# A change to a kernel

A Trainium2 kernel in raw Bass. Each change is traced through the code before it is run; then its result is given, and at the end why.

## The inputs

From the reference program:

~~~python
kernel_name = 'mk_audio_tower_d1_tok_audfeat1024_r4_3d0579'
~~~

The reference program's inputs, by name, type and shape:

~~~text
x: float32 [32, 128, 375]
L0_tok_W: float32 [256, 128]
L0_tok_b: float32 [256]
L0_attn_wq: float32 [256, 256]
L0_attn_bq: float32 [256]
L0_attn_wk: float32 [128, 256]
L0_attn_bk: float32 [128]
L0_attn_wv: float32 [128, 256]
L0_attn_bv: float32 [128]
L0_attn_wo: float32 [256, 256]
L0_attn_bo: float32 [256]
L0_attn_ln_g: float32 [256]
L0_attn_ln_b: float32 [256]
L0_ffn_w_gate: float32 [1024, 256]
L0_ffn_w_up: float32 [1024, 256]
L0_ffn_w_down: float32 [256, 1024]
~~~

## The kernel

This version passes the check below. Parts that the changes do not touch are left out, as marked.

~~~python
import concourse.bass as bass
from concourse import mybir
from contextlib import ExitStack
FP32 = mybir.dt.float32
BF16 = mybir.dt.bfloat16
ALU = mybir.AluOpType
ACT = mybir.ActivationFunctionType
AX = mybir.AxisListType
B, C, T = 32, 128, 375
E = 256
H, HK, D = 16, 8, 16
KV = HK * D
INNER = 1024
P = 125
TILES = T // P
HALVES = E // 128
QUADS = H // 4
STEPS = QUADS * TILES
PARTS = 3
Q_BLOCKS = (0, 0, 0, 1, 1, 2)
K_BLOCKS = (0, 1, 2, 0, 1, 0)
BLOCKS = len(Q_BLOCKS)
Q_RUNS = ((0, 0, 3), (3, 1, 2), (5, 2, 1))
K_RUNS = ((0, 3), (3, 2), (5, 1))
STACK_DMAS = 2
ROWS = BLOCKS * D
SHIFT_ROWS = ROWS + PARTS
HH = H // 2
NJ = INNER // 128
CHUNK = 512
ALPHA = 0.1
LN_EPS = 1e-5
MIN_AMAX = 1e-5
MAX_FACTOR = 127.0 / MIN_AMAX
MAGIC = 12582912.0
VEC = {"tok_b": (0, 256), "ln_g": (256, 512), "ln_b": (512, 768), "bo": (768, 1024), "bv": (1024, 1152)}
WQ, WK, WV, WO, WG, WU, WD = range(7)
SCORES, MAXIMA, PROJECT, EMBED, OUTPUT = 0, 1, 2, 3, -1
USES = [
# ... lines 40 to 59 left out
NAME_AT = {slot: name for slot, name, _ in USES}
STAGE_OF = {name: stage for _, name, stage in USES}
def live(it, stage):
    return not isinstance(it, int) or 0 <= it + stage < B
def clear_semaphores(nc, semaphores):
    with nc.Block() as block:
        @block.sync
        def _(sp):
            for s in semaphores:
                sp.sem_clear(s)
def wait_alone(engine, semaphore, value, passed):
    engine.wait_ge(semaphore, value)
    engine.sem_inc(passed, 1)
def run_iterations(engine, iteration):
    for it in range(-EMBED, 1):
        iteration(it, it % 2)
    with engine.Fori(0, (B - EMBED - 1) // 2) as pair:
        for e in range(2):
            iteration(pair * 2 + (1 + e), (1 + e) % 2)
    for it in range(B - EMBED, B + 1):
        iteration(it, it % 2)
def prepare_weights(nc, ins, w, gu_scratch, down_scratch, sem):
    qkv_t, wo_t, gu_t, down_t, tokw_t, vectors, qk_bias = ins
    with ExitStack() as ctx:
        sb = lambda n, s, d: ctx.enter_context(nc.sbuf_tensor(n, s, d))
        total_ps = ctx.enter_context(nc.psum_tensor("total_ps", [128, CHUNK], FP32))
# ... lines 86 to 136 left out
        def _(pool):
            nc.gpsimd.memset(ones[:, :], 1.0).then_inc(ones_set, 1)
            nc.gpsimd.memset(w.ident[:, :], 0.0).then_inc(ident_zero, 1)
            nc.gpsimd.memset(w.ident16[:, :], 0.0).then_inc(ident_zero, 1)
            nc.gpsimd.memset(w.decay[:, :], 1.0 - ALPHA)
            nc.gpsimd.memset(w.unit_step[:, :], 1.0 / 127.0)
            nc.gpsimd.memset(w.power[:, :], -0.5).then_inc(constants_set, 1)
            pool.wait_ge(ident_zero, 2)
            for m in (w.ident, w.ident16):
                nc.gpsimd.affine_select(out=m[:, :], in_=m[:, :], compare_op=ALU.not_equal, fill=1.0, base=0,
                                        pattern=[[-1, 128]], channel_multiplier=1).then_inc(constants_set, 1)
            pool.wait_ge(constants_set, 3)
        @block.tensor
        def _(pe):
            pe.wait_ge(ones_set, 1)
            pe.wait_ge(sums_ready, 7)
            nc.tensor.matmul(total_ps[:, 0:7], ones[:, :], sums[:, :], start=True, stop=True).then_inc(total_ready, 1)
# ... lines 154 to 168 left out
        def _(dve):
            seen = set()
            for i, src, _, _, load in pieces:
                if load not in seen:
                    seen.add(load)
                    dve.wait_ge(loaded[load], 16)
                if i not in (WU, WD):
                    nc.vector.tensor_reduce(sums[:, i:i + 1], src, axis=AX.XY, op=ALU.add,
                                            apply_absolute_value=True).then_inc(sums_ready, 1)
            dve.wait_ge(halves_ready, 4)
            nc.vector.tensor_tensor(sums[:, WU:WD + 1], half_sums[:, 0:4:2], half_sums[:, 1:4:2], ALU.add)\
                .then_inc(sums_ready, 2)
            dve.wait_ge(total_ready, 1)
# ... lines 182 to 186 left out
            nc.vector.reciprocal(inverse[:, :], w.scale[:, :]).then_inc(vector_step, 1)
            nc.vector.tensor_scalar(w.step[:, :], w.scale[:, :], 1.0 / 127.0, None, ALU.mult)
            dve.wait_ge(vector_step, 2)
            for i in (WG, WU, WD):
                nc.vector.tensor_scalar(src_of[i], src_of[i], inverse[:, i:i + 1], 1.0, ALU.mult, ALU.min)\
                    .then_inc(big_clipped, 1)
                dve.wait_ge(big_clipped, i - WG + 1)
                nc.vector.tensor_scalar(src_of[i], src_of[i], -1.0, MAGIC, ALU.max, ALU.add).then_inc(big_step, 1)
            small = (WQ, WK, WV, WO)
            for i in small:
# ... lines 197 to 199 left out
            for i in small:
                last = nc.vector.tensor_scalar(src_of[i], src_of[i], -1.0, MAGIC, ALU.max, ALU.add)
            last.then_inc(vector_step, 1)
            dve.wait_ge(vector_step, 4)
            for i in small:
                last = nc.vector.tensor_scalar(dst_of[i], src_of[i], -MAGIC, None, ALU.add)
            last.then_inc(vector_step, 1)
            dve.wait_ge(vector_step, 5)
def attention_stage(nc, x, w, resid, resid_sum, k_scratch, q_scratch, shift_scratch, sem):
    with ExitStack() as ctx:
        sb = lambda n, s, d: ctx.enter_context(nc.sbuf_tensor(n, s, d))
        vec = lambda n: w.vec[:, VEC[n][0]:VEC[n][1]]
        scores_ps = ctx.enter_context(nc.psum_tensor("scores_ps", [128, 2, 2, CHUNK], FP32))
        maxima_ps = ctx.enter_context(nc.psum_tensor("maxima_ps", [128, 2, CHUNK], FP32))
        heads_ps = ctx.enter_context(nc.psum_tensor("heads_ps", [128, CHUNK], FP32))
        work_ps = ctx.enter_context(nc.psum_tensor("work_ps", [128, CHUNK], FP32))
# ... lines 216 to 259 left out
        passed = sem("passed")
# ... lines 261 to 294 left out
        H_STEPS, A_STEPS, SPLIT_STEPS, SHIFT_STEPS = 2, 4, 4, 5
        SAVE_COUNT = 16 * len(Q_RUNS)
        tile_cols = lambda t: slice(P * t, P * (t + 1))
        def resid_tiles(b):
            return resid[:, bass.ds(b * TILES, TILES), :]
        def resid_tile(b, t, n=1):
            return resid[:, bass.ds(b * TILES + t, n), :]
        @block.sync
        def _(sp):
            def store_shift(half, b):
                wait_alone(sp, emptied[f"shift{half}"], b + 1, passed)
                if not isinstance(b, int) or b > 0:
                    wait_alone(sp, shift_loaded[half], b * 16, passed)
                sp.dma_start(shift_scratch[half], shift_t[half][:, :]).then_inc(shift_saved[half], 16)
            def load_shift(half, b, parity):
                wait_alone(sp, shift_saved[half], b * 16 + 16, passed)
                sp.dma_start(q_stack[parity][ROWS:SHIFT_ROWS, HH * half:HH * (half + 1), :],
                             shift_scratch[half].rearrange("(p h) n -> p h n", p=PARTS)).then_inc(shift_loaded[half], 16)
            def save_keys(b, parity):
                wait_alone(sp, split_step[0], b * SPLIT_STEPS + SPLIT_STEPS, passed)
                if not isinstance(b, int) or b > 1:
                    for half in range(2):
                        wait_alone(sp, stack_loaded[half], (b - 1) * (STACK_DMAS * 16), passed)
                for at, n in K_RUNS:
                    sp.dma_start(k_scratch[parity, at:at + n].rearrange("r d h n -> (d h) r n"), parts[:, 0, 0:n, :])\
                        .then_inc(parts_saved[0], 16)
            def save_queries(half, b, parity):
                wait_alone(sp, split_step[1 + half], b * SPLIT_STEPS + SPLIT_STEPS, passed)
                if not isinstance(b, int) or b > 1:
                    wait_alone(sp, stack_loaded[half], (b - 1) * (STACK_DMAS * 16), passed)
                for at, part, repeats in Q_RUNS:
                    sp.dma_start(q_scratch[parity, half, at:at + repeats].rearrange("r c n -> c r n"),
                                 parts[:, 1 + half, part, :].unsqueeze(1).broadcast_to((128, repeats, T)))\
                        .then_inc(parts_saved[1 + half], 16)
            def load_stack(half, b, parity):
                wait_alone(sp, parts_saved[0], (b + 1) * SAVE_COUNT, passed)
                wait_alone(sp, parts_saved[1 + half], (b + 1) * SAVE_COUNT, passed)
                heads, pairs = slice(HH * half, HH * (half + 1)), slice(HK // 2 * half, HK // 2 * (half + 1))
                sp.dma_start(q_stack[parity][0:ROWS, heads, :].rearrange("r h n -> r (h n)"),
                             q_scratch[parity, half].rearrange("r (d h) n -> (r d) (h n)", d=D)).then_inc(stack_loaded[half], 16)
                sp.dma_start(k_stack[parity][0:ROWS, pairs, :].rearrange("r h n -> r (h n)"),
                             k_scratch[parity, :, :, pairs, :].rearrange("r d h n -> (r d) (h n)")).then_inc(stack_loaded[half], 16)
# ... lines 337 to 364 left out
            def work_bank_free(name, it):
                order = [u[1] for u in USES]
                at = order.index(name)
                for back in range(1, len(order) + 1):
                    earlier = order[(at - back) % len(order)]
                    b = it - (1 if back > at else 0)
                    if live(b, STAGE_OF[earlier]):
                        pe.wait_ge(emptied[earlier], b + STAGE_OF[earlier] + 1)
                        return
            def turn(dst, src, ident):
                return nc.tensor.transpose(dst, src, ident)
# ... lines 376 to 423 left out
            def slot(i, it):
                if i in NAME_AT and live(it, STAGE_OF[NAME_AT[i]]):
                    work(NAME_AT[i], it)
# ... lines 427 to 495 left out
        def _(act):
            def exps(n, k, s):
                act.wait_ge(scores_ready[n], s * 2 + (k + 1))
                nc.scalar.activation(probs[:, n % TILES, 2 * k:2 * k + 2, :], scores_ps[0:P, k, :, 0:T], ACT.Exp,
                                     scale=float(D) ** -0.5).then_inc(probs_ready[n], 1)
            def copy_heads(q, b):
                act.wait_ge(heads_done[q], b + 1)
                if q == 0 and (not isinstance(b, int) or b > 0):
                    act.wait_ge(filled["back2"], b)
                nc.scalar.activation(heads_sb[:, q, :], heads_ps[:, 0:T], ACT.Copy).then_inc(heads_copied[q], 1)
            def empty(name, it):
                b = it + STAGE_OF[name]
                later = not isinstance(b, int) or b > 0
                act.wait_ge(filled[name], b + 1)
                if name in ("x0", "x1"):
# ... lines 511 to 513 left out
                elif name.startswith("qkv"):
                    t = int(name[3])
                    if t == 0:
                        if later:
                            act.wait_ge(v_scaled, b)
                    ins = nc.scalar.activation(qkv_tokens[:, t, :], work_ps[0:P, :], ACT.Copy, scale=token_scale[:, 0, t:t + 1])
                elif name in ("kT", "q0T", "q1T"):
                    i = ("kT", "q0T", "q1T").index(name)
                    if later:
                        act.wait_ge(split_step[i], b * SPLIT_STEPS)
                    ins = nc.scalar.activation(channels[:, i, :], work_ps[:, 0:T], ACT.Identity,
                                               bias=w.qk_bias[:, i:i + 1], scale=w.scale[:, (WK, WQ, WQ)[i]:(WK, WQ, WQ)[i] + 1])
                else:
                    half = int(name[5])
                    if later:
                        act.wait_ge(shift_saved[half], b * 16)
                    ins = nc.scalar.activation(
# ... lines 531 to 533 left out
            def centre(tiles, src, dst, negmean, done):
                for t in tiles:
                    nc.scalar.activation(dst(t), src(t), ACT.Identity, bias=negmean[:, t:t + 1]).then_inc(done, 1)
            def squares(tiles, src, out, junk, done):
                for t in tiles:
                    nc.scalar.activation(junk[:, t, :], src[:, t, :], ACT.Square, accum_out=out[:, t:t + 1])\
                        .then_inc(done, 1)
            def centre_heads(t, o):
                act.wait_ge(a_stat, o * TILES + t + 1)
                centre([t], lambda t: attn[:, t, :], lambda t: attn[:, t, :], a_negmean, a_centred_ready)
            def square_heads(t, o):
                act.wait_ge(a_centred_ready, o * TILES + t + 1)
                squares([t], attn, a_squares, square_junk[0], a_squares_ready)
            def centre_tokens(t, d):
                if t == 0:
                    wait_alone(act, h_stat, d + 1, passed)
                    if not isinstance(d, int) or d > 0:
                        wait_alone(act, filled["x1"], d, passed)
                centre([t], lambda t: resid_tile(d, t).rearrange("p a e -> p (a e)"),
                       lambda t: h_centred[:, t, :], h_negmean, h_centred_ready)
            def square_tokens(t, d):
                act.wait_ge(h_centred_ready, d * TILES + t + 1)
                squares([t], h_centred, h_squares, square_junk[1], h_squares_ready)
            def square_affine(t, o):
                if t == 0:
                    act.wait_ge(a_affine, o + 1)
                squares([t], attn, u_squares, square_junk[0], u_squares_ready)
# ... lines 561 to 573 left out
            def do_extras(n, k, it):
                for work, which, stage in extras.get((n, k), ()):
                    if live(it, stage):
                        work(which, it + stage)
            def slot(i, it):
                name = NAME_AT.get(i)
                if name and not name.startswith(("tok", "back", "wo")) and live(it, STAGE_OF[name]):
                    empty(name, it)
            def iteration(it, parity):
                for n in range(STEPS):
                    slot(2 * n, it)
                    if live(it, SCORES):
                        exps(n, 0, it + SCORES)
                    do_extras(n, 0, it)
                    slot(2 * n + 1, it)
                    if live(it, SCORES):
                        exps(n, 1, it + SCORES)
                    do_extras(n, 1, it)
            run_iterations(act, iteration)
        @block.vector
        def _(dve):
# ... lines 595 to 597 left out
            def maximum(n, u, m):
                q, t = divmod(n, TILES)
                if n % (STEPS // 2) == 0 and u == 0 and (not isinstance(m, int) or m > 0):
                    dve.wait_ge(shift_step[n // (STEPS // 2)], m * SHIFT_STEPS)
                dve.wait_ge(max_ready[n // 2], m * 8 + (4 * (n % 2) + u + 1))
                head = 4 * q + u
                nc.vector.tensor_reduce(maxima[:, t, head:head + 1], maxima_ps[0:P, u % 2, 0:T], axis=AX.X, op=ALU.max)\
                    .then_inc(max_taken[n // 2], 1)
            def scan(direction, d):
                decay = w.decay[:, :].broadcast_to((C, T))
                if direction == 0:
                    dve.wait_ge(x_loaded, d * 16 + 16)
                    nc.vector.tensor_scalar(x_ends[:, :], x_sb[:, 0:T:T - 1], 1.0 / ALPHA, None, ALU.mult)\
                        .then_inc(ends_ready, 1)
                    if not isinstance(d, int) or d > 0:
# ... lines 613 to 615 left out
                    nc.vector.tensor_tensor_scan(average[:, :], decay, x_sb[:, :], initial=x_ends[:, 0:1],
                                                 op0=ALU.mult, op1=ALU.add).then_inc(scanned, 1)
                else:
                    nc.vector.tensor_tensor_scan(backward[:, :][:, ::-1], decay, x_sb[:, :][:, ::-1],
                                                 initial=x_ends[:, 1:2], op0=ALU.mult, op1=ALU.add).then_inc(scanned, 1)
            def embed(name, d):
                if name == "tok01" and (not isinstance(d, int) or d > 0):
                    dve.wait_ge(h_centred_ready, d * TILES)
                dve.wait_ge(filled[name], d + 1)
                for i, t in enumerate((0, 1) if name == "tok01" else (2,)):
                    last = nc.vector.scalar_tensor_tensor(
                        out=resid_tile(d, t).rearrange("p a e -> p (a e)"), in0=work_ps[0:P, E * i:E * (i + 1)],
                        scalar=ALPHA / 2, in1=vec("tok_b"), op0=ALU.mult, op1=ALU.add, accum_out=h_sum[:, t:t + 1])
                last.then_inc(emptied[name], 1)
                if name == "tok2":
                    dve.wait_ge(emptied[name], d + 1)
                    nc.vector.tensor_scalar(h_negmean[:, :], h_sum[:, :], -1.0 / E, None, ALU.mult).then_inc(h_stat, 1)
            def take_heads(t, o):
                name = f"back{t}"
# ... lines 635 to 644 left out
                dve.wait_ge(emptied[name], o + 1)
                nc.vector.tensor_scalar(a_negmean[:, t:t + 1], a_sum[:, t:t + 1], -1.0 / E, None, ALU.mult)\
                    .then_inc(a_stat, 1)
            def project_out(name, o):
                dve.wait_ge(filled[name], o + 1)
                dve.wait_ge(bias_added, o + 1)
                for i, t in enumerate((0, 1) if name == "wo01" else (2,)):
                    tile = resid_tile(o, t).rearrange("p a e -> p (a e)")
                    last = nc.vector.scalar_tensor_tensor(
                        out=tile, in0=work_ps[0:P, E * i:E * (i + 1)], scalar=out_scale[:, 0, t:t + 1],
                        in1=tile, op0=ALU.mult, op1=ALU.add, accum_out=resid_sum[:, bass.ds(o * TILES + t, 1)])
                last.then_inc(emptied[name], 1)
            def largest(t, src, amax, inverse, done, b):
                nc.vector.tensor_reduce(amax[:, t:t + 1], src[:, t, :], axis=AX.X, op=ALU.max,
                                        apply_absolute_value=True).then_inc(done, 1)
                if t == TILES - 1:
                    dve.wait_ge(done, b * (TILES + 1) + TILES)
                    nc.vector.reciprocal(inverse, amax[:, :]).then_inc(done, 1)
            def scale_factors(small, gain, amax, scales, weight_steps, done, b):
                limit, top, inverse, factor = (small[:, small.shape[1] - 4 + i, :] for i in range(4))
                nc.vector.tensor_scalar(limit, gain, MAX_FACTOR, None, ALU.mult).then_inc(done, 1)
                nc.vector.tensor_tensor(top, gain, amax[:, :], ALU.mult).then_inc(done, 1)
                dve.wait_ge(done, b * 4 + 2)
                nc.vector.scalar_tensor_tensor(out=factor, in0=inverse, scalar=127.0, in1=limit,
                                               op0=ALU.mult, op1=ALU.min).then_inc(done, 1)
                n = weight_steps.shape[1]
                nc.vector.scalar_tensor_tensor(
                    out=scales, in0=top.unsqueeze(1).broadcast_to((P, n, TILES)), scalar=MIN_AMAX,
                    in1=weight_steps.unsqueeze(2).broadcast_to((P, n, TILES)), op0=ALU.max, op1=ALU.mult).then_inc(done, 1)
            def slot(i, it):
                name = NAME_AT.get(i)
                if not name or not live(it, STAGE_OF[name]):
                    return
                b = it + STAGE_OF[name]
                if name.startswith("tok"):
                    embed(name, b)
                elif name.startswith("back"):
                    take_heads(int(name[4]), b)
                elif name.startswith("wo"):
                    project_out(name, b)
            def scale_heads(t, o):
                if t == 0:
                    dve.wait_ge(a_step, o * A_STEPS + 2)
                nc.vector.scalar_tensor_tensor(out=attn[:, t, :], in0=attn[:, t, :], scalar=a_small[:, 1, t:t + 1],
                                               in1=vec("ln_g"), op0=ALU.mult, op1=ALU.mult).then_inc(a_multiplied, 1)
            def largest_head(t, o):
                if t == 0:
                    dve.wait_ge(a_affine, o + 1)
                largest(t, attn, u_amax, a_small[:, 6, :], u_amax_ready, o)
            def largest_token(t, d):
                dve.wait_ge(h_centred_ready, d * TILES + t + 1)
                if t == 0 and (not isinstance(d, int) or d > 0):
                    dve.wait_ge(h_scaled, d * 4)
                largest(t, h_centred, h_amax, h_small[:, 4, :], h_amax_ready, d)
            def head_factors(_, o):
                dve.wait_ge(a_step, o * A_STEPS + A_STEPS)
                scale_factors(a_small, a_small[:, 3, :], u_amax, out_scale[:, :, :], w.step[0:P, WO:WO + 1], a_scaled, o)
            def token_factors(_, d):
                dve.wait_ge(h_step, d * H_STEPS + H_STEPS)
                if not isinstance(d, int) or d > 0:
                    dve.wait_ge(emptied["qkv2"], d)
                scale_factors(h_small, h_small[:, 1, :], h_amax, token_scale[:, :, :], w.unit_step[0:P, :], h_scaled, d)
# ... lines 707 to 711 left out
                (6, 0): [(scale_heads, 1, OUTPUT)],
                (7, 1): [(largest_head, 0, OUTPUT), (largest_head, 1, OUTPUT)],
                (7, 3): [(largest_head, 2, OUTPUT), (largest_token, 1, EMBED)],
                (8, 0): [(largest_token, 0, EMBED)],
                (8, 3): [(head_factors, 0, OUTPUT)],
                (10, 0): [(largest_token, 2, EMBED)],
                (10, 1): [(token_factors, 0, EMBED)],
            }
            def iteration(it, parity):
                for n in range(STEPS):
                    slot(2 * n, it)
                    for u in range(4):
                        if u == 2:
                            slot(2 * n + 1, it)
                        if live(it, MAXIMA):
                            maximum(n, u, it + MAXIMA)
                        for work, which, stage in extras.get((n, u), ()):
                            if live(it, stage):
                                work(which, it + stage)
            run_iterations(dve, iteration)
        @block.gpsimd
        def _(pool):
            ts, tt = nc.gpsimd.tensor_scalar, nc.gpsimd.tensor_tensor
            half_power = w.power[:, :]
            for p in range(2):
                nc.gpsimd.memset(k_stack[p][ROWS:SHIFT_ROWS, :, :], 1.0).then_inc(rows_of_ones, 1)
            pool.wait_ge(rows_of_ones, 2)
            def scale_values(m, parity):
                wait_alone(pool, emptied["qkv2"], m + 1, passed)
                if not isinstance(m, int) or m > 1:
                    wait_alone(pool, heads_done[QUADS - 1], m - 1, passed)
                heads = values[parity][:, :, :, 0:D]
                ts(heads, qkv_tokens[:, :, E + KV:E + 2 * KV].rearrange("p t (h d) -> p t h d", d=D),
                   w.scale[0:P, WV:WV + 1], 0.0, ALU.mult, ALU.add).then_inc(v_scaled, 1)
            def add_value_bias(m, parity):
                heads = values[parity][:, :, :, 0:D]
                wait_alone(pool, v_scaled, m + 1, passed)
                tt(heads, heads,
                   vec("bv").rearrange("p (h d) -> p h d", d=D).unsqueeze(1).broadcast_to((P, TILES, HK, D)),
                   ALU.add).then_inc(v_ready, 1)
            def split_shift(half, b):
                step = lambda k: b * SHIFT_STEPS + k
                done = shift_step[half]
                part = lambda i: shift_parts[:, half, :, i, :]
                wait_alone(pool, max_taken[STEPS // 4 - 1 if half == 0 else STEPS // 2 - 1], b * 8 + 8, passed)
                if not isinstance(b, int) or b > 0:
                    wait_alone(pool, filled[f"shift{half}"], b, passed)
                ts(shift_rest[:, :, :], maxima[:, :, HH * half:HH * (half + 1)], -1.0, 0.0, ALU.mult, ALU.add).then_inc(done, 1)
                wait_alone(pool, done, step(1), passed)
                ts(part(0), shift_rest[:, :, :], 1.0, 0.0, ALU.mult, ALU.add).then_inc(done, 1)
                wait_alone(pool, done, step(2), passed)
                tt(shift_rest[:, :, :], shift_rest[:, :, :], part(0), ALU.subtract).then_inc(done, 1)
                wait_alone(pool, done, step(3), passed)
                ts(part(1), shift_rest[:, :, :], 1.0, 0.0, ALU.mult, ALU.add).then_inc(done, 1)
                wait_alone(pool, done, step(4), passed)
                tt(part(2), shift_rest[:, :, :], part(1), ALU.subtract).then_inc(done, 1)
            def split_parts(i, b):
                name = ("kT", "q0T", "q1T")[i]
                step = lambda k: b * SPLIT_STEPS + k
                wait_alone(pool, emptied[name], b + 1, passed)
                if not isinstance(b, int) or b > 0:
                    wait_alone(pool, parts_saved[i], b * SAVE_COUNT, passed)
                ts(parts[:, i, 0, :], channels[:, i, :], 1.0, 0.0, ALU.mult, ALU.add).then_inc(split_step[i], 1)
                wait_alone(pool, split_step[i], step(1), passed)
                tt(channels[:, i, :], channels[:, i, :], parts[:, i, 0, :], ALU.subtract).then_inc(split_step[i], 1)
                wait_alone(pool, split_step[i], step(2), passed)
                ts(parts[:, i, 1, :], channels[:, i, :], 1.0, 0.0, ALU.mult, ALU.add).then_inc(split_step[i], 1)
                wait_alone(pool, split_step[i], step(3), passed)
                tt(parts[:, i, 2, :], channels[:, i, :], parts[:, i, 1, :], ALU.subtract).then_inc(split_step[i], 1)
            def gain_of_tokens(c):
                wait_alone(pool, h_squares_ready, c * TILES + TILES, passed)
                ts(h_small[:, 0, :], h_squares[:, :], (1.0 + LN_EPS) / E, LN_EPS * LN_EPS, ALU.mult, ALU.add)\
                    .then_inc(h_step, 1)
                pool.wait_ge(h_step, c * H_STEPS + 1)
                tt(h_small[:, 1, :], h_small[:, 0, :], half_power, ALU.pow).then_inc(h_step, 1)
            def quantise_tokens(c):
                wait_alone(pool, h_scaled, c * 4 + 4, passed)
                for t in range(TILES):
                    last = ts(h_centred[:, t, :], h_centred[:, t, :], h_small[:, 5, t:t + 1], MAGIC, ALU.mult, ALU.add)
                last.then_inc(h_quantised, 1)
            def gain_of_norm(o):
                wait_alone(pool, a_squares_ready, o * TILES + TILES, passed)
                ts(a_small[:, 0, :], a_squares[:, :], 1.0 / E, LN_EPS, ALU.mult, ALU.add).then_inc(a_step, 1)
                pool.wait_ge(a_step, o * A_STEPS + 1)
                tt(a_small[:, 1, :], a_small[:, 0, :], half_power, ALU.pow).then_inc(a_step, 1)
            def add_norm_bias(o):
                pool.wait_ge(a_multiplied, o * TILES + TILES)
                tt(attn[:, :, :], attn[:, :, :], vec("ln_b").unsqueeze(1).broadcast_to((P, TILES, E)), ALU.add)\
                    .then_inc(a_affine, 1)
            def gain_of_heads(o):
                wait_alone(pool, u_squares_ready, o * TILES + TILES, passed)
                ts(a_small[:, 2, :], u_squares[:, :], 1.0 / E, LN_EPS, ALU.mult, ALU.add).then_inc(a_step, 1)
                pool.wait_ge(a_step, o * A_STEPS + 3)
                tt(a_small[:, 3, :], a_small[:, 2, :], half_power, ALU.pow).then_inc(a_step, 1)
            def quantise_heads(o):
                wait_alone(pool, a_scaled, o * 4 + 4, passed)
                for t in range(TILES):
                    last = ts(attn[:, t, :], attn[:, t, :], a_small[:, 7, t:t + 1], MAGIC, ALU.mult, ALU.add)
                last.then_inc(a_quantised, 1)
            def add_scans(d):
                pool.wait_ge(scanned, d * 2 + 2)
                tt(average[:, :], average[:, :], backward[:, :], ALU.add).then_inc(average_ready, 1)
            def add_bias(o):
                tt(resid_tiles(o), resid_tiles(o), vec("bo").unsqueeze(1).broadcast_to((P, TILES, E)),
                   ALU.add).then_inc(bias_added, 1)
            def iteration(it, parity):
                o, s, m, c, d = it + OUTPUT, it + SCORES, it + MAXIMA, it + PROJECT, it + EMBED
                if live(it, SCORES):
                    split_shift(1, s)
                if live(it, MAXIMA):
                    scale_values(m, 1 - parity)
                    split_parts(2, m)
                    add_value_bias(m, 1 - parity)
                if live(it, EMBED):
                    add_scans(d)
                if live(it, OUTPUT):
                    add_bias(o)
                    gain_of_norm(o)
                if live(it, PROJECT):
                    split_parts(0, c)
                if live(it, OUTPUT):
                    add_norm_bias(o)
                if live(it, MAXIMA):
                    split_shift(0, m)
                if live(it, PROJECT):
                    split_parts(1, c)
                if live(it, OUTPUT):
                    gain_of_heads(o)
                    quantise_heads(o)
                if live(it, EMBED):
                    gain_of_tokens(d)
                    quantise_tokens(d)
            run_iterations(pool, iteration)
def feed_forward_stage(nc, w, resid, resid_sum, gu_scratch, down_scratch, out):
    with ExitStack() as ctx:
        sb = lambda n, s, d: ctx.enter_context(nc.sbuf_tensor(n, s, d))
        semaphores = []
        def sem(name):
            semaphores.append(ctx.enter_context(nc.semaphore(name)))
            return semaphores[-1]
        gate_up_ps = ctx.enter_context(nc.psum_tensor("gate_up_ps", [128, 2, 2, CHUNK], FP32))
        turned_ps = ctx.enter_context(nc.psum_tensor("turned_ps", [128, 2, CHUNK], FP32))
        x_ps = ctx.enter_context(nc.psum_tensor("x_ps", [128, CHUNK], FP32))
        down_ps = ctx.enter_context(nc.psum_tensor("down_ps", [128, CHUNK], FP32))
        gu = sb("f_gu", [128, HALVES, 2 * INNER], BF16)
        down_w = sb("f_down", [128, NJ, E], BF16)
        junk = sb("f_junk", [P, TILES, E], BF16)
        x_negmean = sb("f_x_negmean", [P, B * TILES], FP32)
        x_centred = sb("f_x_centred", [P, TILES, E], FP32)
        x_squares = sb("f_x_squares", [P, TILES], FP32)
        x_amax = sb("f_x_amax", [P, TILES], FP32)
        x_small = sb("f_x_small", [P, 6, TILES], FP32)
        x_ints = sb("f_x_ints", [P, TILES, E], FP32)
        gate_up_scale = [sb(f"f_gate_up_scale{p}", [P, 2, TILES], FP32) for p in range(2)]
        x_ints_t = [sb(f"f_x_ints_t{p}", [128, HALVES, T], BF16) for p in range(2)]
        silu = sb("f_silu", [P, 2, CHUNK], FP32)
        product = sb("f_product", [P, TILES, INNER], FP32)
        product_amax = sb("f_product_amax", [P, TILES], FP32)
        product_small = sb("f_product_small", [P, 2, TILES], FP32)
        down_scale = sb("f_down_scale", [P, TILES], FP32)
        product_ints = sb("f_product_ints", [P, TILES, INNER], FP32)
        product_t = sb("f_product_t", [128, NJ, P], BF16)
        result = [sb(f"f_result{p}", [P, TILES, E], FP32) for p in range(2)]
        weights_loaded = sem("f_weights_loaded")
        passed = sem("f_passed")
        negmean_ready = sem("f_negmean_ready")
        centred_ready = sem("f_centred_ready")
        squares_ready = sem("f_squares_ready")
        amax_ready = sem("f_amax_ready")
        x_step = sem("f_x_step")
        factor_ready = sem("f_factor_ready")
        top_ready = sem("f_top_ready")
        x_quantised = sem("f_x_quantised")
        scales_ready = sem("f_scales_ready")
        x_turned = sem("f_x_turned")
        x_copied = sem("f_x_copied")
        gate_up_ready = sem("f_gate_up_ready")
        silu_ready = sem("f_silu_ready")
        product_ready = sem("f_product_ready")
        product_amax_ready = sem("f_product_amax_ready")
        product_step = sem("f_product_step")
        product_quantised = sem("f_product_quantised")
        turned = sem("f_turned")
        copied = sem("f_copied")
        down_ready = sem("f_down_ready")
        result_ready = sem("f_result_ready")
        saved = [sem(f"f_saved{p}") for p in range(2)]
        clear_semaphores(nc, semaphores)
        block = ctx.enter_context(nc.Block())
        FINISH, GATE, TURN, NORM = -1, 0, 1, 2
        tile_cols = lambda t: slice(P * t, P * (t + 1))
        later = lambda b: not isinstance(b, int) or b > 0
        def resid_tile(b, t):
            return resid[:, bass.ds(b * TILES + t, 1), :].rearrange("p a e -> p (a e)")
        def run(engine, iteration):
            for it in range(-NORM, 1):
                iteration(it, it % 2)
            with engine.Fori(0, (B - NORM - 2) // 2) as pair:
                for e in range(2):
                    iteration(pair * 2 + (1 + e), (1 + e) % 2)
            for it in range(B - NORM - 1, B + 1):
                iteration(it, it % 2)
        def finishing(t, it):
            return (it, 0) if t == 2 else (it - 1, t + 1)
        @block.sync
        def _(sp):
            def iteration(it, parity):
                if live(it, FINISH):
                    b = it + FINISH
                    wait_alone(sp, result_ready, b * TILES + TILES, passed)
                    sp.dma_start(out[bass.ds(b, 1)].rearrange("a (t p) e -> p (a t) e", p=P), result[1 - parity][:, :, :])\
                        .then_inc(saved[1 - parity], 16)
            sp.dma_start(gu[:, :, :], gu_scratch).then_inc(weights_loaded, 16)
            sp.dma_start(down_w[:, :, :], down_scratch).then_inc(weights_loaded, 16)
            run(sp, iteration)
            for p in range(2):
                sp.wait_ge(saved[p], 16 * (B // 2))
        @block.tensor
        def _(pe):
            def gate_up(b, t, c, parity):
                if c == 0 and t == 0:
                    pe.wait_ge(x_copied, b * 2 + 2)
                before = 2 * t + c - 1
                if t > 0 or later(b):
                    pe.wait_ge(silu_ready, b * 6 + before)
                    pe.wait_ge(product_ready, b * 6 + before)
                for which in range(2):
                    for half in range(HALVES):
                        c0 = which * INNER + c * CHUNK
                        last = nc.tensor.matmul(gate_up_ps[0:P, c, which, :], x_ints_t[parity][:, half, tile_cols(t)],
                                                gu[:, half, c0:c0 + CHUNK], start=(half == 0), stop=(half == HALVES - 1))
                last.then_inc(gate_up_ready, 1)
            def turn_product(b, t):
                pe.wait_ge(product_quantised, b * TILES + (t + 1))
                if t > 0 or later(b):
                    pe.wait_ge(copied, b * TILES + t)
                for i in range(2):
                    for j in range(NJ // 2):
                        c0 = 128 * (NJ // 2 * i + j)
                        last = nc.tensor.transpose(turned_ps[:, i, P * j:P * (j + 1)], product_ints[:, t, c0:c0 + 128],
                                                   w.ident[0:P, 0:P])
                last.then_inc(turned, 1)
            def down(b, t):
                pe.wait_ge(copied, b * TILES + (t + 1))
                if t > 0 or later(b):
                    pe.wait_ge(result_ready, b * TILES + t)
                for j in range(NJ):
                    last = nc.tensor.matmul(down_ps[0:P, 0:E], product_t[:, j, :], down_w[:, j, :],
                                            start=(j == 0), stop=(j == NJ - 1))
                last.then_inc(down_ready, 1)
            def turn_x(half, b):
                if half == 0:
                    pe.wait_ge(x_quantised, b + 1)
                    if later(b):
                        pe.wait_ge(x_copied, b * 2)
                else:
                    pe.wait_ge(x_copied, b * 2 + 1)
                for t in range(TILES):
                    last = nc.tensor.transpose(x_ps[:, tile_cols(t)], x_ints[:, t, 128 * half:128 * (half + 1)],
                                               w.ident[0:P, 0:P])
                last.then_inc(x_turned, 1)
            def iteration(it, parity):
                for t in range(TILES):
                    fb, ft = finishing(t, it)
                    if live(fb, 0):
                        turn_product(fb, ft)
                    if t == TILES - 1 and live(it, TURN):
                        turn_x(0, it + TURN)
                    if live(it, GATE):
                        gate_up(it, t, 0, parity)
                    if live(it, GATE):
                        gate_up(it, t, 1, parity)
                    if t == TILES - 1 and live(it, TURN):
                        turn_x(1, it + TURN)
                    if live(fb, 0):
                        down(fb, ft)
            pe.wait_ge(weights_loaded, 32)
            run(pe, iteration)
        @block.scalar
        def _(act):
            def gate(b, t, c, parity):
                act.wait_ge(gate_up_ready, b * 6 + (2 * t + c + 1))
                if c == 0 and t == 0:
                    act.wait_ge(scales_ready, b + 1)
                if t > 0 or later(b):
                    act.wait_ge(product_ready, b * 6 + (2 * t + c - 1))
                nc.scalar.activation(silu[:, c, :], gate_up_ps[0:P, c, 0, :], ACT.Silu,
                                     scale=gate_up_scale[parity][:, 0, t:t + 1]).then_inc(silu_ready, 1)
            def copy_turned(b, t):
                act.wait_ge(turned, b * TILES + (t + 1))
                if t > 0 or later(b):
                    act.wait_ge(down_ready, b * TILES + t)
                nc.scalar.activation(product_t[:, :, :].rearrange("p (i j) n -> p i (j n)", i=2),
                                     turned_ps[:, :, 0:P * NJ // 2], ACT.Copy, bias=-MAGIC).then_inc(copied, 1)
            def copy_x(half, b, parity):
                act.wait_ge(x_turned, b * 2 + (half + 1))
                nc.scalar.activation(x_ints_t[parity][:, half, :], x_ps[:, 0:T], ACT.Copy, bias=-MAGIC)\
                    .then_inc(x_copied, 1)
            def norm(t, b):
                if t == 1:
                    if not later(b):
                        act.wait_ge(negmean_ready, 1)
                    if later(b):
                        wait_alone(act, x_quantised, b, passed)
                    for i in range(TILES):
                        last = nc.scalar.activation(x_centred[:, i, :], resid_tile(b, i), ACT.Identity,
                                                    bias=x_negmean[:, bass.ds(b * TILES + i, 1)])
                    last.then_inc(centred_ready, 1)
                elif t == 2:
                    act.wait_ge(centred_ready, b + 1)
                    for i in range(TILES):
                        last = nc.scalar.activation(junk[:, i, :], x_centred[:, i, :], ACT.Square,
                                                    accum_out=x_squares[:, i:i + 1])
                    last.then_inc(squares_ready, 1)
            def iteration(it, parity):
                for t in range(TILES):
                    fb, ft = finishing(t, it)
                    if live(fb, 0):
                        copy_turned(fb, ft)
                    if t == TILES - 1 and live(it, TURN):
                        copy_x(0, it + TURN, 1 - parity)
                    if live(it, GATE):
                        gate(it, t, 0, parity)
                    if live(it, GATE):
                        gate(it, t, 1, parity)
                    if t == TILES - 1 and live(it, TURN):
                        copy_x(1, it + TURN, 1 - parity)
                    if live(it, NORM):
                        norm(t, it + NORM)
            run(act, iteration)
        @block.vector
        def _(dve):
            def multiply(b, t, c, parity):
                dve.wait_ge(silu_ready, b * 6 + (2 * t + c + 1))
                if c == 0 and t == 0:
                    dve.wait_ge(scales_ready, b + 1)
                if c == 0 and later(b):
                    dve.wait_ge(product_quantised, b * TILES + (t - 2))
                nc.vector.scalar_tensor_tensor(
                    out=product[:, t, CHUNK * c:CHUNK * (c + 1)], in0=gate_up_ps[0:P, c, 1, :],
                    scalar=gate_up_scale[parity][:, 1, t:t + 1], in1=silu[:, c, :], op0=ALU.mult, op1=ALU.mult)\
                    .then_inc(product_ready, 1)
            def largest(b, t):
                dve.wait_ge(product_ready, b * 6 + (2 * t + 2))
                col = slice(t, t + 1)
                nc.vector.tensor_reduce(product_amax[:, col], product[:, t, :], axis=AX.X, op=ALU.max,
                                        apply_absolute_value=True).then_inc(product_amax_ready, 1)
                dve.wait_ge(product_amax_ready, b * TILES + (t + 1))
                nc.vector.reciprocal(product_small[:, 0, col], product_amax[:, col]).then_inc(product_step, 1)
                nc.vector.tensor_scalar(down_scale[:, col], product_amax[:, col], MIN_AMAX, w.step[0:P, WD:WD + 1],
                                        ALU.max, ALU.mult)
                dve.wait_ge(product_step, b * 6 + (2 * t + 1))
                nc.vector.tensor_scalar(product_small[:, 1, col], product_small[:, 0, col], 127.0, MAX_FACTOR,
                                        ALU.mult, ALU.min).then_inc(product_step, 1)
            def finish(b, t, parity):
                dve.wait_ge(down_ready, b * TILES + (t + 1))
                if t == 0 and (not isinstance(b, int) or b > 1):
                    dve.wait_ge(saved[parity], (b - parity) * 8)
                nc.vector.scalar_tensor_tensor(out=result[parity][:, t, :], in0=down_ps[0:P, 0:E], scalar=down_scale[:, t:t + 1],
                                               in1=resid_tile(b, t), op0=ALU.mult, op1=ALU.add).then_inc(result_ready, 1)
            def norm(t, b):
                if t == 1:
                    dve.wait_ge(centred_ready, b + 1)
                    nc.vector.tensor_reduce(x_amax[:, :], x_centred[:, :, :], axis=AX.X, op=ALU.max,
                                            apply_absolute_value=True).then_inc(amax_ready, 1)
                    dve.wait_ge(amax_ready, b * 2 + 1)
                    nc.vector.reciprocal(x_small[:, 4, :], x_amax[:, :]).then_inc(amax_ready, 1)
            def scale_x(b, parity):
                limit, top, inverse, factor = (x_small[:, i, :] for i in range(2, 6))
                gain = x_small[:, 1, :]
                dve.wait_ge(x_step, b * 2 + 2)
                nc.vector.tensor_tensor(top, gain, x_amax[:, :], ALU.mult).then_inc(top_ready, 1)
                nc.vector.tensor_scalar(limit, gain, MAX_FACTOR, None, ALU.mult).then_inc(factor_ready, 1)
                dve.wait_ge(factor_ready, b * 2 + 1)
                nc.vector.scalar_tensor_tensor(out=factor, in0=inverse, scalar=127.0, in1=limit,
                                               op0=ALU.mult, op1=ALU.min).then_inc(factor_ready, 1)
                dve.wait_ge(top_ready, b + 1)
                if not isinstance(b, int) or b > 1:
                    dve.wait_ge(silu_ready, (b - 1) * 6)
                nc.vector.scalar_tensor_tensor(
                    out=gate_up_scale[parity][:, :, :], in0=top.unsqueeze(1).broadcast_to((P, 2, TILES)), scalar=MIN_AMAX,
                    in1=w.step[0:P, WG:WU + 1].unsqueeze(2).broadcast_to((P, 2, TILES)), op0=ALU.max, op1=ALU.mult)\
                    .then_inc(scales_ready, 1)
            nc.vector.tensor_scalar(x_negmean[:, :], resid_sum[:, :], -1.0 / E, None, ALU.mult).then_inc(negmean_ready, 1)
            def iteration(it, parity):
                for t in range(TILES):
                    fb, ft = finishing(t, it)
                    if live(it, GATE):
                        multiply(it, t, 0, parity)
                        multiply(it, t, 1, parity)
                    if live(it, GATE):
                        largest(it, t)
                    if live(fb, 0):
                        finish(fb, ft, parity if t == TILES - 1 else 1 - parity)
                    if live(it, NORM):
                        norm(t, it + NORM)
                    if t == 0 and live(it, TURN):
                        scale_x(it + TURN, 1 - parity)
            run(dve, iteration)
        @block.gpsimd
        def _(pool):
            ts, tt = nc.gpsimd.tensor_scalar, nc.gpsimd.tensor_tensor
            def quantise_product(b, t):
                wait_alone(pool, product_step, b * 6 + (2 * t + 2), passed)
                if later(b):
                    wait_alone(pool, turned, b * TILES + (t - 2), passed)
                ts(product_ints[:, t, :], product[:, t, :], product_small[:, 1, t:t + 1], MAGIC, ALU.mult, ALU.add)\
                    .then_inc(product_quantised, 1)
            def gain_of_x(b):
                wait_alone(pool, squares_ready, b + 1, passed)
                ts(x_small[:, 0, :], x_squares[:, :], 1.0 / E, LN_EPS, ALU.mult, ALU.add).then_inc(x_step, 1)
                pool.wait_ge(x_step, b * 2 + 1)
                tt(x_small[:, 1, :], x_small[:, 0, :], w.power[:, :], ALU.pow).then_inc(x_step, 1)
            def quantise_x(b):
                wait_alone(pool, factor_ready, b * 2 + 2, passed)
                if later(b):
                    wait_alone(pool, x_turned, b * 2, passed)
                for t in range(TILES):
                    last = ts(x_ints[:, t, :], x_centred[:, t, :], x_small[:, 5, t:t + 1], MAGIC, ALU.mult, ALU.add)
                last.then_inc(x_quantised, 1)
            def iteration(it, parity):
                for t in range(TILES):
                    if live(it, GATE):
                        quantise_product(it, t)
                    if t == 0 and live(it, TURN):
                        quantise_x(it + TURN)
                if live(it, NORM):
                    gain_of_x(it + NORM)
            run(pool, iteration)
class Weights:
    pass
def audio_tower_kernel(nc, x, tokw_t, qkv_t, wo_t, gu_t, down_t, vectors, qk_bias, out):
    w = Weights()
    k_scratch = nc.dram_tensor("k_scratch", (2, BLOCKS, D, HK, T), BF16, kind="Internal").ap()
    q_scratch = nc.dram_tensor("q_scratch", (2, 2, BLOCKS, E // 2, T), BF16, kind="Internal").ap()
    shift_scratch = nc.dram_tensor("shift_scratch", (2, PARTS * HH, T), BF16, kind="Internal").ap()
    gu_scratch = nc.dram_tensor("gu_scratch", (128, HALVES, 2 * INNER), BF16, kind="Internal").ap()
    down_scratch = nc.dram_tensor("down_scratch", (128, NJ, E), BF16, kind="Internal").ap()
    with ExitStack() as ctx:
        sb = lambda n, s, d: ctx.enter_context(nc.sbuf_tensor(n, s, d))
        w.qkv = sb("w_qkv", [128, HALVES, E + 2 * KV], BF16)
        w.wo = sb("w_wo", [128, HALVES, E], BF16)
        w.tokw = sb("w_tok", [C, E], FP32)
        w.vec = sb("w_vec", [P, vectors.shape[1]], FP32)
        w.qk_bias = sb("w_qk_bias", [128, 3], FP32)
        w.scale = sb("w_scale", [128, 7], FP32)
        w.step = sb("w_step", [128, 7], FP32)
        w.ident = sb("w_ident", [128, 128], FP32)
        w.ident16 = sb("w_ident16", [128, 128], BF16)
        w.unit_step = sb("w_unit_step", [128, 1], FP32)
        w.decay = sb("w_decay", [C, 1], FP32)
        w.power = sb("w_power", [P, TILES], FP32)
        resid = sb("resid", [P, B * TILES, E], FP32)
        resid_sum = sb("resid_sum", [P, B * TILES], FP32)
        with ExitStack() as first_stages:
            sem = lambda n: first_stages.enter_context(nc.semaphore(n))
            prepare_weights(nc, (qkv_t, wo_t, gu_t, down_t, tokw_t, vectors, qk_bias), w, gu_scratch, down_scratch, sem)
            attention_stage(nc, x, w, resid, resid_sum, k_scratch, q_scratch, shift_scratch, sem)
        feed_forward_stage(nc, w, resid, resid_sum, gu_scratch, down_scratch, out)
def kernel(**inputs):
    import numpy as np
    import concourse.bacc as bacc
    from concourse.bass_utils import run_bass_kernel_spmd
    a = {k: np.asarray(v) for k, v in inputs.items()}
    g = lambda n: a["L0_attn_" + n]
    by_channel = lambda m: m.reshape((-1, HH, D) + m.shape[1:]).swapaxes(1, 2).reshape(m.shape)
    row = lambda *xs: np.ascontiguousarray(np.concatenate(xs)[None, :])
    arrays = {
        "x": np.ascontiguousarray(a["x"]),
        "tokw_t": np.ascontiguousarray(a["L0_tok_W"].T),
        "qkv_t": np.ascontiguousarray(np.concatenate([by_channel(g("wq")), by_channel(g("wk")), g("wv")]).T),
        "wo_t": np.ascontiguousarray(g("wo").T),
        "gu_t": np.ascontiguousarray(np.concatenate([a["L0_ffn_w_gate"], a["L0_ffn_w_up"]]).T),
        "down_t": np.ascontiguousarray(a["L0_ffn_w_down"].T),
        "vectors": row(a["L0_tok_b"], g("ln_g"), g("ln_b"), g("bo"), g("bv")),
        "qk_bias": np.ascontiguousarray(np.concatenate([by_channel(g("bk")), by_channel(g("bq"))]).reshape(3, 128).T),
    }
    nc = bacc.Bacc("TRN2", target_bir_lowering=False, num_devices=1)
    args = [nc.dram_tensor(n, v.shape, mybir.dt.from_np(v.dtype), kind="ExternalInput").ap() for n, v in arrays.items()]
    out = nc.dram_tensor("out", (B, T, E), FP32, kind="ExternalOutput").ap()
    audio_tower_kernel(nc, *args, out)
    result = run_bass_kernel_spmd(nc, [arrays], core_ids=[0])
    return result.results[0]["out"]
~~~

## The check

Each version is built for the chip and then run in the instruction-level simulator with its race detector on. The run must end, and the outputs must be finite and agree with the reference within bounds. A version can fail by a data race, a semaphore race, a deadlock, NaN or inf, wrong values, a read of memory that it has not written, or a refusal by the build. The simulator fills memory that was never written with NaN and refuses most reads of bytes that still belong to an earlier tile.

## Change 1, to the kernel above

~~~diff
--- before.py
+++ after.py
@@ -899,6 +899,7 @@
         clear_semaphores(nc, semaphores)
         block = ctx.enter_context(nc.Block())
         FINISH, GATE, TURN, NORM = -1, 0, 1, 2
+        X_STEPS = 3
         tile_cols = lambda t: slice(P * t, P * (t + 1))
         later = lambda b: not isinstance(b, int) or b > 0
         def resid_tile(b, t):
@@ -1079,12 +1080,11 @@
             def scale_x(b, parity):
                 limit, top, inverse, factor = (x_small[:, i, :] for i in range(2, 6))
                 gain = x_small[:, 1, :]
-                dve.wait_ge(x_step, b * 2 + 2)
-                nc.vector.tensor_tensor(top, gain, x_amax[:, :], ALU.mult).then_inc(top_ready, 1)
-                nc.vector.tensor_scalar(limit, gain, MAX_FACTOR, None, ALU.mult).then_inc(factor_ready, 1)
-                dve.wait_ge(factor_ready, b * 2 + 1)
+                dve.wait_ge(x_step, b * X_STEPS + X_STEPS)
+                dve.wait_ge(amax_ready, b * 2 + 2)
                 nc.vector.scalar_tensor_tensor(out=factor, in0=inverse, scalar=127.0, in1=limit,
                                                op0=ALU.mult, op1=ALU.min).then_inc(factor_ready, 1)
+                nc.vector.tensor_tensor(top, gain, x_amax[:, :], ALU.mult).then_inc(top_ready, 1)
                 dve.wait_ge(top_ready, b + 1)
                 if not isinstance(b, int) or b > 1:
                     dve.wait_ge(silu_ready, (b - 1) * 6)
@@ -1120,10 +1120,14 @@
             def gain_of_x(b):
                 wait_alone(pool, squares_ready, b + 1, passed)
                 ts(x_small[:, 0, :], x_squares[:, :], 1.0 / E, LN_EPS, ALU.mult, ALU.add).then_inc(x_step, 1)
-                pool.wait_ge(x_step, b * 2 + 1)
+                pool.wait_ge(x_step, b * X_STEPS + 1)
+                if later(b):
+                    wait_alone(pool, top_ready, b, passed)
                 tt(x_small[:, 1, :], x_small[:, 0, :], w.power[:, :], ALU.pow).then_inc(x_step, 1)
+                wait_alone(pool, x_step, b * X_STEPS + 2, passed)
+                ts(x_small[:, 2, :], x_small[:, 1, :], MAX_FACTOR, 0.0, ALU.mult, ALU.add).then_inc(x_step, 1)
             def quantise_x(b):
-                wait_alone(pool, factor_ready, b * 2 + 2, passed)
+                wait_alone(pool, factor_ready, b + 1, passed)
                 if later(b):
                     wait_alone(pool, x_turned, b * 2, passed)
                 for t in range(TILES):
~~~

### Trace

**Step 1. The hunks, in order.**
- Hunk 1 adds `X_STEPS = 3` in `feed_forward_stage`. It touches no memory.
- Hunk 2, `scale_x` on Vector: `x_step` is awaited at `b*3+3`, and a wait on `amax_ready` at `b*2+2` is added. The `limit` instruction, its increment of `factor_ready` and the wait `factor_ready >= b*2+1` go away. `factor` (column 5 of `x_small`) now precedes `top` (column 3).
- Hunk 3, `gain_of_x` on GpSimd: its first self-wait becomes `b*3+1`. A wait `top_ready >= b` is added before the `pow` when `later(b)`. A self-wait at `b*3+2` and a GpSimd write of column 2 with a third `x_step` increment are added.
- Hunk 3, `quantise_x`: it now waits `factor_ready >= b+1`.

`feed_forward_stage` is printed whole, so the deciding lines are all visible.

**Step 2. Trips.** `run` executes `it` = -2, -1, 0, then `Fori(0, 14)` with two iterations each (`it` 1 to 28), then 29 to 32. On GpSimd, `quantise_x(it+1)` stands at `t == 0` and `gain_of_x(it+2)` at the end. On Vector, `norm(1, it+2)` stands at `t == 1` and `scale_x(it+1)` at the end of `t == 0`. So for one b:
- `norm(1, b)` and `gain_of_x(b)` belong to `it = b-2`.
- `scale_x(b)` and `quantise_x(b)` belong to `it = b-1`.

**Step 3. Do the `x_step` counts agree?** Each `gain_of_x` increments three times.
- b=0: self-wait 1, self-wait 2, Vector waits 3.
- b=10: 31, 32, 33.
- b=31: 94, 95, 96, which is all there is.

Could the variance increment of b+1 stand in for the missing limit increment of b? `quantise_x(b)` precedes `gain_of_x(b+1)` on GpSimd and waits `factor_ready >= b+1`. That increment comes from a `factor` that already waited for `x_step >= 3b+3`. The third increment of b is therefore complete before the next group begins, and no wait can be met by a foreign increment.

**Step 4. `factor_ready`.** One increment per b remains, on `factor`. The wait values are 1 at b=0, 11 at b=10 and 32 at b=31, matching the totals. `factor(b+1)` needs `x_step >= 3b+6`, whose increments lie behind `quantise_x(b)`. No other line waits on this semaphore. Counts and order close.

**Step 5. `amax_ready`.** `norm(1, b)` increments it twice, with `dve.wait_ge(amax_ready, b * 2 + 1)` between. At b=0 the reduce gives 1 and the reciprocal gives 2, in `it = -2`. `scale_x(0)` waits 2 in `it = -1`. At b=31 the wait is 64, reached in `it = 29` and awaited in `it = 30`. The next reduce, for b+1, is queued after `scale_x(b)`, so no later increment can satisfy the wait early.

**Step 6. Does `factor` read finished operands?** It reads `inverse`, column 4, written by the reciprocal. The removed self-wait on `factor_ready` had stood before this read. The Trainium skill's Vector engine page warns that the drain alone does not make a same-engine read-after-write safe; a semaphore or an intervening op does. Here `dve.wait_ge(amax_ready, b * 2 + 2)` names the reciprocal itself. `limit`, column 2, now comes from GpSimd and is covered by `x_step >= 3b+3`. Both sources are closed.

**Step 7. Does `top` read finished operands?** It reads `gain`, column 1, from the second `x_step` increment, and `x_amax` from the reduce. Both waits above stand ahead of it. Its reader, the `gate_up_scale` instruction, still has `dve.wait_ge(top_ready, b + 1)` between. The swap with `factor` carries no data, since the columns are 3 and 5.

**Step 8. Is `limit` on GpSimd written from a finished gain?** The `pow` writes column 1 and makes the count 3b+2. `wait_alone(pool, x_step, b * X_STEPS + 2, passed)` precedes the read. The operands are SBUF FP32 of shape `[P, 3]`, the same kind as the neighbouring `ts`. No PSUM is involved. `MAX_FACTOR, 0.0, mult, add` gives gain × 12.7e6 plus zero, the former value. Column 2 is written every trip before its read, b=0 included.

**Step 9. Can GpSimd overwrite `gain` while `top(b-1)` reads it?** `factor` now precedes `top`, so `factor_ready` no longer implies that `top` has read. The added `wait_alone(pool, top_ready, b, passed)` precedes the `pow`. At b=1 it needs one increment, from `top(0)`. At b=31 it needs 31, from `top(30)`. `top(b)` itself needs `gain_of_x(b)`, so it cannot supply that count. Skipping the wait at b=0 leaves no earlier reader. This closes.

**Step 10. Can GpSimd overwrite `limit` while `factor(b-1)` reads it?** `quantise_x(b-1)` comes earlier in the same GpSimd iteration and waits `factor_ready >= b`. That increment marks completion of the reader. The write of column 2 follows it.

**Step 11. Column 0 and `x_squares`.** The variance write for b follows the self-wait at `(b-1)*3+2`, which marks the previous `pow` finished. `x_squares` is rewritten only after Scalar waits `x_quantised`, then centres and squares. The variance read of the earlier trip is complete by then through its own self-wait.

**Step 12. Column 5.** `factor(b)` could overwrite what `quantise_x(b-1)` reads. Scalar waits `x_quantised >= b` before centring b, and `squares_ready` then releases `gain_of_x(b)`. `factor(b)` needs the latter's third increment. That chain covers the last of the three GpSimd reads. The GPSIMD page warns that cores may run apart between instructions, but `x_quantised` is on the last `ts`, each core works through its instructions in turn, and completion counts all eight cores.

**Step 13. `x_amax`, column 4, column 3 and `x_centred`.**
- The reduce for b+1 follows `scale_x(b)`, in which `top_ready >= b+1` has been awaited. `top` and the earlier `factor` in Vector's FIFO queue have both read.
- `top(b)` rewrites column 3. Its former reader incremented `scales_ready`, which `multiply(b-1, 0, 0)` awaits at b before `scale_x(b)`.
- Scalar overwrites `x_centred` only after `x_quantised`. That now depends on `factor`, hence on `amax_ready >= 2b+2`, so the Vector reduce has read it.

**Step 14. Can the new GpSimd wait close a cycle?** In `it = b-2`, GpSimd waits for `top(b-1)` after passing `quantise_x(b-1)`, which already awaited `factor(b-1)`. `top` follows `factor` on Vector with no wait between. The silu wait lies after `top`. `x_step` for b-1 was completed in the previous GpSimd iteration. Vector's `amax_ready` wait is met by its own earlier work. Start-up at `it = -1`: `scale_x(0)`, then `quantise_x(0)`, then `gain_of_x(1)` with `top_ready >= 1`. No cycle appears. At `it = 30` `gain_of_x` is no longer live, and `scale_x(31)` uses the sums from `it = 29`.

**Step 15. Builder matters.** `X_STEPS` is bound before the closures run. Symbolic products by 3 resemble `b * 6`. Several Vector waits in a row already occur in this stage. `passed` is incremented but nowhere awaited, and no tensor is added.

**Step 16. Weighing.** The riskiest new access is the GpSimd `pow` over `x_small[:, 1, :]` after `top` moved behind `factor`. `wait_alone(pool, top_ready, b, passed)` closes it. The other moved read, `inverse` in `factor`, is closed by the `amax_ready` wait. No fault was found. The forecast is that the version builds, ends and matches the reference.

Verdict before the run: it passes the check (chance of passing: 95 in 100).

### Result

The version passed the check. It also gave the right result on a Trainium2 chip.

## Why change 1 passed

A near version failed with a data race:

~~~text
RaceCondition: Single-core race (core 0)
WRITE(f_x_small) without proper synchronization with prior op READ(f_x_small) which is DVE instruction #2794, but this WRITE is only synchronized with DVE instructions through #2793.
Prior Instruction I-6679 : DVE TensorTensor out=[dt.float32@f_x_small_set+9:[[18, 125], [1, 3]]] in=[dt.float32@f_x_small_set+3:[[18, 125], [1, 3]], dt.float32@f_x_amax_set:[[3, 125], [1, 3]]] op=AluOpType.mult  update:S[f_top_ready]++1
[cut]
~~~

From that version to this one:

~~~diff
--- before.py
+++ after.py
@@ -1122,4 +1122,6 @@
                 ts(x_small[:, 0, :], x_squares[:, :], 1.0 / E, LN_EPS, ALU.mult, ALU.add).then_inc(x_step, 1)
                 pool.wait_ge(x_step, b * X_STEPS + 1)
+                if later(b):
+                    wait_alone(pool, top_ready, b, passed)
                 tt(x_small[:, 1, :], x_small[:, 0, :], w.power[:, :], ALU.pow).then_inc(x_step, 1)
                 wait_alone(pool, x_step, b * X_STEPS + 2, passed)
~~~

The easiest place to break is column 1 of `x_small`. The change puts `top`, which reads `gain`, behind `factor` on Vector. `factor_ready >= b`, awaited in `quantise_x(b-1)` before `gain_of_x(b)`, therefore no longer shows that `top(b-1)` has read. In the former code `top` was issued first, so the same signal covered it. The line that holds is `wait_alone(pool, top_ready, b, passed)` ahead of the `pow`.

The near version lacks exactly that wait. Its message names the reader: a DVE TensorTensor mult at `f_x_small_set+3`, column 1 of three-wide columns, updating `f_top_ready`. That is `top`, instruction #2794. The write is ordered only through #2793, likely `factor`. The cut message does not print the writing instruction; it is likely the `pow`, since only `tt(x_small[:, 1, :], ...)` writes column 1.

The other moved reads hold too. `inverse` is covered by `dve.wait_ge(amax_ready, b * 2 + 2)`, and `limit` by the third `x_step` increment. The deciding rule comes from the code and the message: a wait on an instruction's increment does not cover an instruction issued after it.

The trace in hindsight. The forecast was right. Step 9 decided it: it saw that `factor_ready` had stopped covering `top` and named the `top_ready` wait, which the near version's race confirms. Recounted: `x_step` ends at 32 × 3 = 96, `amax_ready` at 64, `factor_ready` at 32, and `top(30)` brings `top_ready` to 31, the value awaited at b=31. The simulator pass settles the doubts of steps 14 and 15 about a cycle and a refused build. The chip's right result agrees but does not by itself prove each ordering. No step rested on left-out lines.

To carry over. When a change swaps two instructions on one engine, list every wait on the first one's semaphore that also protected the other's reads, and check that each later overwrite on another engine waits for the instruction that now comes last.
